# A change to a kernel

A Trainium2 kernel in Tile for eight cores. Each change is traced through the code before it is run; then its result is given, and at the end why.

## The inputs

From the reference program:

~~~python
kernel_name = 'mk_adj_preln_d2_adj_r2_e0e623'
~~~

The reference program's inputs, by name, type and shape, before any split over the cores:

~~~text
x: bfloat16 [3327, 256]
adj: bfloat16 [3327, 3327]
L0_gnn_W_sa: bfloat16 [256, 256]
L0_gnn_a_sa: bfloat16 [1, 512]
L0_gnn_W_gcnb: bfloat16 [256, 256]
L0_gnn_b_gcnb: bfloat16 [256]
L0_gnn_Wa: bfloat16 [1, 512]
L0_gnn_ba: bfloat16 [1]
L0_gnn_Wb: bfloat16 [1, 512]
L0_gnn_bb: bfloat16 [1]
L1_gnn_weight: bfloat16 [256, 256]
L1_gnn_bias: bfloat16 [256]
L1_gnn_node_w: bfloat16 [256, 1]
L1_gnn_edge_w: bfloat16 [256, 256]
~~~

## The kernel

This version passes the check below.

~~~python
import concourse.bass as bass
import numpy as np
from concourse import mybir
from concourse.masks import make_identity
BF = mybir.dt.bfloat16
F32 = mybir.dt.float32
ACT = mybir.ActivationFunctionType
ALU = mybir.AluOpType
AX = mybir.AxisListType
N = 3327
RL = 416
SL = 3328
BIG = 9.0e15
EPS = 1e-5
NR = [128, 128, 128, 32]
OFF = [0, 128, 256, 384]
def input_shard_spec():
    return {}
def kernel(tc, ins, outs):
    nc = tc.nc
    x, adj, out = ins["x"], ins["adj"], outs[0]
    W_sa, a_sa = ins["L0_gnn_W_sa"], ins["L0_gnn_a_sa"]
    W_g, b_g = ins["L0_gnn_W_gcnb"], ins["L0_gnn_b_gcnb"]
    Wa, ba, Wb, bb = ins["L0_gnn_Wa"], ins["L0_gnn_ba"], ins["L0_gnn_Wb"], ins["L0_gnn_bb"]
    W1, b1 = ins["L1_gnn_weight"], ins["L1_gnn_bias"]
    nw, Ew = ins["L1_gnn_node_w"], ins["L1_gnn_edge_w"]
    G = [list(range(8))]
    MM = nc.tensor.matmul
    V, A, P = nc.vector, nc.scalar, nc.gpsimd
    pid = nc.partition_id()
    base = nc.snap(pid * RL)
    with (
        tc.sbuf_pool(name="cst", bufs=1) as cst,
        tc.sbuf_pool(name="wk", bufs=2) as wk,
        tc.psum_pool(name="pb", bufs=2) as pb,
        tc.psum_pool(name="psm", bufs=4) as psm,
    ):
        def big():
            return pb.tile([128, 2, 512], F32, name="big", tag="big")
        def small(shape, dt):
            return psm.tile(shape, dt, name="small", tag="small")
        def sb(shape, dt, name, tag=None):
            return cst.tile(shape, dt, name=name, tag=tag or name)
        ms_scope = tc.manual_schedule(engines={mybir.EngineType.PE, mybir.EngineType.DVE, mybir.EngineType.Activation,
                                               mybir.EngineType.Pool, mybir.EngineType.SP})
        ms_scope.__enter__()
        xl = sb([128, 4, 256], BF, "xl")
        nc.sync.dma_start(out=xl[:, 0:3, :], in_=x[bass.ds(base, 384), :].rearrange("(b q) d -> q b d", b=3))
        qbase = nc.snap(pid * 415 + (pid * 6 + 6) // 7 + 384)
        nc.sync.dma_start(out=xl[0:32, 3, :], in_=x[bass.ds(qbase, 32), :])
        adjb = sb([128, 3, SL], BF, "adjb")
        adjq = sb([128, 832], BF, "adjq")
        def load_adj(b):
            nc.sync.dma_start(out=adjb[:, b, 0:N], in_=adj[bass.ds(base + 128 * b, 128), :])
        def load_adjq():
            for g in range(4):
                n = 832 if g < 3 else 831
                nc.sync.dma_start(out=adjq[32 * g:32 * g + 32, 0:n], in_=adj[bass.ds(qbase, 32), 832 * g:832 * g + n])
        wsx = sb([128, 2, 262], BF, "wsx")
        A.dma_start(out=wsx[:, :, 0:256], in_=W_sa[:, :].rearrange("(a p) k -> p a k", a=2))
        vrow = sb([12, 128], BF, "vrow")
        A.dma_start(out=vrow[8:12, :], in_=a_sa[0, :].rearrange("(r k) -> r k", k=128))
        ew = sb([128, 2, 256], BF, "ew")
        A.dma_start(out=ew[:], in_=Ew[:, :].rearrange("(a p) k -> p a k", a=2))
        nc.sync.dma_start(out=adjb[:, 0, 0:4 * RL], in_=adj[bass.ds(base, 128), 0:4 * RL])
        slot = sb([32, 2], F32, "slot")
        V.memset(slot[:], 1.0)
        spare = nc.inline_tensor(np.array([[1, 0]] * 7 + [[0, 1]], dtype=np.float32))
        nc.sync.dma_start(out=slot[0:1, :], in_=spare[bass.ds(pid, 1), :])
        nc.sync.dma_start(out=adjb[:, 0, 4 * RL:N], in_=adj[bass.ds(base, 128), 4 * RL:N])
        wgx = sb([128, 2, 258], BF, "wgx")
        nc.sync.dma_start(out=wgx[:, :, 0:256], in_=W_g[:, :].rearrange("(a p) k -> p a k", a=2))
        load_adj(1)
        bgr = sb([1, 258], BF, "bgr")
        w1x = sb([128, 2, 258], BF, "w1x")
        b1b = sb([128, 256], BF, "b1b")
        def late_loads(src):
            V.tensor_copy(adjb[0:1, 2, 0:1], src)
            load_adj(2)
            load_adjq()
            nc.sync.dma_start(out=w1x[:, :, 0:256], in_=W1[:, :].rearrange("(a p) k -> p a k", a=2))
            nc.sync.dma_start(out=w1x[:, :, 256:257], in_=nw[:, :].rearrange("(a p) o -> p a o", a=2))
            nc.sync.dma_start(out=b1b[:], in_=b1[:].unsqueeze(0).to_broadcast([128, 256]))
        sra = sb([128, 26], F32, "sra")
        ga = sb([128, 26, 258], BF, "ga")
        hda = sb([128, 26, 258], BF, "hda")
        h1Ta = sb([128, 24, 2, 128], BF, "h1Ta")
        h1Tq = sb([128, 8, 2, 32], BF, "h1Tq")
        supa = sb([128, 26, 258], BF, "supa")
        lga = sb([128, 26], F32, "lga")
        fin = sb([128, 24, 256], BF, "fin")
        finq = sb([32, 8, 256], BF, "finq")
        cc_scope = tc.collective(replica_groups=G, sems=24, shared_outs=[
            sra[:], ga[:], hda[:], h1Ta[:], h1Tq[:], supa[:, :, 0:256], lga[:], fin[:], finq[:]])
        cc = cc_scope.__enter__()
        free_sems = list(cc.sems)
        nhalf = sb([128, 4], F32, "nhalf")
        V.memset(nhalf[:], -0.5)
        scr = sb([128, 1], F32, "scr")
        A.activation(scr[:], nhalf[:, 0:1], ACT.Exp)
        P.dma_start(out=vrow[0:4, :], in_=Wa[0, :].rearrange("(r k) -> r k", k=128))
        P.dma_start(out=vrow[4:8, :], in_=Wb[0, :].rearrange("(r k) -> r k", k=128))
        ident = sb([128, 128], BF, "ident")
        make_identity(nc, ident[:])
        ones = sb([128, 512], BF, "ones")
        V.memset(ones[:], 1.0)
        V.memset(supa[:, :, 256:258], 1.0)
        onesf = sb([128, 128], F32, "onesf")
        V.memset(onesf[:], 1.0)
        identf = sb([128, 128], F32, "identf")
        V.tensor_copy(identf[:], ident[:])
        sel4 = sb([128, 32], BF, "sel4")
        V.tensor_reduce(sel4[:], ident[:].rearrange("p (g i) -> p i g", g=4), axis=AX.X, op=ALU.max)
        rep4 = sb([128, 4, 32], F32, "rep4")
        dupm = sb([128, 1], F32, "dupm")
        V.tensor_scalar(dupm[:], identf[:, 112:113], -1.0e30, None, op0=ALU.mult)
        pr = sb([128, 4, 6], F32, "pr")
        V.memset(pr[:], 0.0)
        lgl = sb([128, 4], F32, "lgl")
        V.memset(lgl[:], 0.0)
        P.dma_start(out=bgr[:, 0:256], in_=b_g[:].unsqueeze(0))
        P.dma_start(out=bgr[:, 256:257], in_=ba[:].unsqueeze(0))
        P.dma_start(out=bgr[:, 257:258], in_=bb[:].unsqueeze(0))
        def warm(n):
            jk = small([128, 512], F32)
            for i in range(n):
                MM(jk[:], lhsT=ones[:, 0:128], rhs=ones[:], start=True, stop=True)
        def send(pairs):
            s = free_sems.pop(0)
            inc = 0
            for dst, src, pat, sizes in pairs:
                inc += cc.remote_dma_broadcast_einops(dst, src, remote_sem=s, repeat=pat, **({"sizes": sizes} if sizes else {}))
            cc.wait_inc(s, inc, acquire=[d for d, _, _, _ in pairs])
        def send_rows(dst, src, b, w):
            if b < 3:
                send([(dst[:, 8 * b:8 * b + 8, 0:w], src[:, b, 0:w], "R q d -> S q R d", None)])
            else:
                send([(dst[:, 24:26, 0:w], src[0:32, 3, 0:w], "R (h p) d -> S (R p) h d", {"h": 2})])
        def send_cols(dst, src):
            send([(dst[:, 0:24].rearrange("q (b R) -> q b R", b=3), src[:, 0:3], "R q b -> S q b R", None),
                  (dst[:, 24:26], src[0:32, 3:4], "R (h p) o -> S (R p) (h o)", {"h": 2})])
        adjT = sb([128, 26, RL], BF, "adjT")
        qc = sb([128, 3, 256], BF, "qc")
        def evac(eng, dst, src):
            (V.tensor_copy if eng is V else A.copy)(dst, src)
        def chunk_group(dst, pick, o, n, eng):
            c0 = 8 * n
            w = min(8, 26 - c0)
            tp = small([128, 8, 128], BF)
            for c in range(c0, c0 + w):
                nc.tensor.transpose(tp[:, c - c0, :], pick(c), ident[:])
            evac(eng, dst[:, c0:c0 + w, o:o + 128], tp[:, :w, :])
        def quad_repeat(src, E_):
            qx = wk.tile([128, 2, 4, 32], BF, name="qx", tag="qx")
            E_.tensor_copy(qx[:], src[:, 384:448].rearrange("p (h k) -> p h k", h=2).unsqueeze(2).to_broadcast([128, 2, 4, 32]))
            return qx
        def quad_transposes(dst, src, qx, eng):
            tp = small([128, 8, 128], BF)
            for e in range(2):
                for b in range(3):
                    nc.tensor.transpose(tp[:, 3 * e + b, :], src[:, 448 * e + 128 * b:448 * e + 128 * b + 128], ident[:])
            for h in range(2):
                nc.tensor.transpose(tp[:, 6 + h, :], qx[:, h].rearrange("p g k -> p (g k)"), ident[:])
            for e in range(2):
                evac(eng, dst[:, 0:24, 384:416].rearrange("p (b g e) i -> p e b g i", b=3, e=2)[:, e],
                              tp[:, 3 * e:3 * e + 3, :].rearrange("p b (g i) -> p b g i", g=4))
            for g in range(4):
                V.tensor_copy(dst[32 * g:32 * g + 32, 24:26, 384:416], tp[32 * g:32 * g + 32, 6:8, 32 * g:32 * g + 32])
        def gather_quads(b, E_):
            av = adjb[:, b, 0:2912].rearrange("p (R i) -> p R i", R=7)
            qv = qc[:, b, :].rearrange("p (h R k) -> p h R k", h=2, R=8)
            E_.tensor_copy(qv[:, :, 0:7, :], av[:, :, 384:416].rearrange("p R (h k) -> p h R k", h=2))
            E_.tensor_copy(qv[:, :, 7, :], adjb[:, b, 3295:3327].rearrange("p (h k) -> p h k", h=2))
            E_.memset(qc[:, b, 112:113], 1.0)
        def adj_group(b, n, eng):
            def pick(c):
                if c < 24:
                    o = (c % 8) * RL + 128 * (c // 8)
                    return adjb[:, b, o:o + 128]
                return qc[:, b, 128 * (c - 24):128 * (c - 24) + 128]
            chunk_group(adjT, pick, OFF[b], n, eng)
        def adj_pairs(b, g, eng):
            o = OFF[b]
            tp = small([128, 8, 128], BF)
            for k in range(6):
                c0 = (2 * g + k % 2) * RL + 128 * (k // 2)
                nc.tensor.transpose(tp[:, k, :], adjb[:, b, c0:c0 + 128], ident[:])
            evac(eng, adjT[:, 0:24, o:o + 128].rearrange("p (b R) q -> p b R q", b=3)[:, :, 2 * g:2 * g + 2, :],
                 tp[:, 0:6, :].rearrange("p (b r) q -> p b r q", b=3))
        def mask_in_place(ap):
            P.tensor_scalar(ap, ap, BIG, -BIG, op0=ALU.mult, op1=ALU.add)
        adjr = sb([128, 832], BF, "adjr")
        def gather_adjq(E_):
            for e in range(2):
                E_.tensor_copy(adjr[:, 448 * e:448 * e + 384], adjq[:, RL * e:RL * e + 384])
            rv = adjr[:, 384:448].rearrange("p (h e k) -> p h e k", h=2, e=2)
            for e in range(2):
                n = 128 if e == 0 else 96
                E_.tensor_copy(rv[:n, :, e, :], adjq[:n, RL * e + 384:RL * e + 416].rearrange("p (h k) -> p h k", h=2))
            E_.tensor_copy(rv[96:128, :, 1, :], adjq[96:128, 799:831].rearrange("p (h k) -> p h k", h=2))
            E_.memset(adjr[96:128, 400:401], 1.0)
        def norm(src, dst, b, mean, rstd):
            nr = NR[b]
            V.tensor_scalar(dst[:nr, b, :], src[:nr, b, :], mean[:nr], rstd[:nr], op0=ALU.subtract, op1=ALU.mult)
        def relu(eng, dst, src):
            if eng is V:
                V.tensor_scalar(dst, src, 0.0, None, op0=ALU.max)
            else:
                A.activation(dst, src, ACT.Relu)
        h0l = sb([128, 4, 256], BF, "h0l")
        h0T = sb([128, 2, RL], BF, "h0T")
        ss = sb([128, 4, 2], F32, "ss")
        nsr = sb([128, 4], F32, "nsr")
        DC = sb([128, 4, 2], F32, "DC")
        gl = sb([128, 4, 258], BF, "gl")
        hdl = sb([128, 4, 258], BF, "hdl")
        vcol = sb([128, 12], BF, "vcol")
        wsT = sb([128, 2, 256], BF, "wsT")
        urep = sb([128, 2, 2, 128], BF, "urep")
        ewT = sb([128, 2, 256], BF, "ewT")
        Mhl = sb([128, 2, 2, 256], BF, "Mhl")
        Mf = sb([128, 2, 256], F32, "Mf")
        def load_m():
            tp = small([128, 2, 2, 128], BF)
            for kc in range(2):
                for a in range(2):
                    nc.tensor.transpose(tp[:, kc, a, :], ew[:, a, 128 * kc:128 * kc + 128], ident[:])
            A.copy(ewT[:], tp[:].rearrange("p k a d -> p k (a d)"))
            yield
            mp = small([128, 2, 256], F32)
            for a in range(2):
                for kc in range(2):
                    MM(mp[:, a, :], lhsT=ewT[:, kc, 128 * a:128 * a + 128], rhs=ewT[:, kc, :], start=(kc == 0), stop=(kc == 1))
            yield
            A.copy(Mf[:], mp[:])
            yield
            P.tensor_copy(Mhl[:, 0], Mf[:])
            P.tensor_tensor(Mhl[:, 1], Mf[:], Mhl[:, 0], op=ALU.subtract)
            yield
        warm(4)
        tw = small([128, 2, 2, 128], BF)
        for kc in range(2):
            for a in range(2):
                nc.tensor.transpose(tw[:, kc, a, :], wsx[:, a, 128 * kc:128 * kc + 128], ident[:])
        A.copy(wsT[:], tw[:].rearrange("p k a d -> p k (a d)"))
        warm(3)
        lm = load_m()
        next(lm)
        vt = small([128, 12], BF)
        nc.tensor.transpose(vt[:], vrow[:], ident[0:12, 0:12])
        warm(1)
        mv0 = sb([128, 4, 2], F32, "mv0")
        rs0 = sb([128, 4, 2], F32, "rs0")
        s0 = sb([128, 4, 6], F32, "s0")
        def bn(b):
            V.bn_stats(s0[:NR[b], b, :], xl[:NR[b], b, :])
        def ag(b):
            V.bn_aggr(mv0[:NR[b], b, :], s0[:NR[b], b, :])
        def ep(b):
            V.tensor_scalar(rs0[:NR[b], b, 1:2], mv0[:NR[b], b, 1:2], EPS, None, op0=ALU.add)
            P.tensor_tensor(rs0[:NR[b], b, 0:1], rs0[:NR[b], b, 1:2], nhalf[:NR[b], 0:1], op=ALU.pow)
        bn(0)
        bn(1)
        ag(0)
        bn(2)
        ep(0)
        ag(1)
        bn(3)
        ep(1)
        ag(2)
        V.tensor_copy(vcol[:], vt[:])
        ep(2)
        ag(3)
        norm(xl, h0l, 0, mv0[:, 0, 0:1], rs0[:, 0, 0:1])
        ep(3)
        P.tensor_tensor(rs0[0:32, 3, 0:1], rs0[0:32, 3, 0:1], slot[:, 0:1], op=ALU.mult)
        up = small([128, 2, 2], F32)
        for a in range(2):
            for kc in range(2):
                MM(up[:, a, :], lhsT=wsT[:, kc, 128 * a:128 * a + 128],
                   rhs=vcol[:, 8:12].rearrange("p (s k) -> p k s", k=2)[:, kc, :], start=(kc == 0), stop=(kc == 1))
        next(lm)
        norm(xl, h0l, 1, mv0[:, 1, 0:1], rs0[:, 1, 0:1])
        def turn_h0(b, eng):
            o, nr = OFF[b], NR[b]
            tp = small([128, 2, 128], BF)
            for a in range(2):
                nc.tensor.transpose(tp[:, a, :nr], h0l[:nr, b, 128 * a:128 * a + 128], ident[:nr, :nr])
            relu(eng, h0T[:, :, o:o + nr], tp[:, :, :nr])
        turn_h0(0, A)
        uv = wsx[:, :, 256:260].rearrange("p a (s t) -> p a s t", t=2)
        V.tensor_copy(uv[:, :, :, 0], up[:])
        vv = vcol[:, 0:8].rearrange("p (w i a) -> p a i w", w=2, i=2)
        V.tensor_copy(wsx[:, :, 260:262], vv[:, :, 1, :])
        V.tensor_tensor(uv[:, :, :, 1], up[:], uv[:, :, :, 0], op=ALU.subtract)
        turn_h0(1, V)
        next(lm)
        adj_pairs(0, 0, A)
        norm(xl, h0l, 2, mv0[:, 2, 0:1], rs0[:, 2, 0:1])
        V.tensor_copy(wgx[:, :, 256:258], vv[:, :, 0, :])
        norm(xl, h0l, 3, mv0[:, 3, 0:1], rs0[:, 3, 0:1])
        P.tensor_copy(urep[:], wsx[:, :, 256:258].unsqueeze(3).to_broadcast([128, 2, 2, 128]))
        next(lm)
        p1, p2 = {}, {}
        def project(b, w):
            o, nr = OFF[b], NR[b]
            t, n, p = ((wsx, 262, p1), (wgx, 258, p2))[w]
            for a in range(2):
                MM(p[b][:nr, 0:n], lhsT=h0T[:, a, o:o + nr], rhs=t[:, a, :], start=(a == 0), stop=(a == 1))
        for b in range(2):
            pp = big()
            p1[b], p2[b] = pp[:, 0, :], pp[:, 1, :]
        def keep(b):
            V.tensor_copy(pr[:NR[b], b, :], p1[b][:NR[b], 256:262])
        def hd(b, eng):
            nr = NR[b]
            if eng is V:
                V.tensor_scalar(hdl[:nr, b, 0:256], p1[b][:nr, 0:256], DC[:nr, b, 1:2], None, op0=ALU.mult)
            else:
                A.activation(hdl[:nr, b, 0:256], p1[b][:nr, 0:256], ACT.Copy, scale=DC[:nr, b, 1:2])
        def g_out(b, eng):
            (V.tensor_copy if eng is V else A.copy)(gl[:NR[b], b, :], p2[b][:NR[b], 0:258])
            if b == 3:
                V.scalar_tensor_tensor(gl[0:1, 3, :], bgr[:], slot[0:1, 1:2], p2[b][0:1, 0:258], op0=ALU.mult, op1=ALU.add)
            send_rows(ga, gl, b, 258)
        project(0, 0)
        project(1, 0)
        turn_h0(2, V)
        turn_h0(3, V)
        adj_pairs(0, 1, A)
        keep(0)
        keep(1)
        p1[2] = small([128, 512], F32)
        p1[3] = small([128, 512], F32)
        project(2, 0)
        project(3, 0)
        keep(2)
        keep(3)
        project(0, 1)
        project(1, 1)
        P.tensor_copy(rep4[:], sel4[:].unsqueeze(1).to_broadcast([128, 4, 32]))
        prv = pr[:, :, 0:4].rearrange("p b (s t) -> p b s t", t=2)
        V.tensor_tensor(ss[:], prv[:, :, :, 0], prv[:, :, :, 1], op=ALU.add)
        V.tensor_scalar(nsr[:], ss[:, :, 1], -0.99, None, op0=ALU.mult)
        send_cols(sra, nsr)
        A.activation(DC[:], ss[:], ACT.Exp, scale=-0.01)
        g_out(0, V)
        g_out(1, V)
        hd(2, A)
        hd(3, A)
        slp = small([128, RL], F32)
        for k in range(4):
            MM(slp[:], lhsT=urep[:, k % 2, k // 2, :], rhs=h0T[:, k % 2, :], start=(k == 0), stop=(k == 3))
        slb = sb([128, RL], F32, "slb")
        A.copy(slb[:], slp[:])
        hd(0, V)
        hd(1, V)
        adj_pairs(0, 2, V)
        adj_pairs(0, 3, V)
        E = sb([128, 26, RL], BF, "E", tag="E")
        def exps(c0, c1):
            for c in range(c0, c1):
                A.activation(E[:, c, :], slb[:], ACT.Exp, bias=sra[:, c:c + 1], scale=-0.99)
        def mins(lo, hi, cs):
            for c0 in cs:
                c1 = min(26, c0 + 4)
                V.tensor_tensor(E[:, c0:c1, lo:hi], E[:, c0:c1, lo:hi], adjT[:, c0:c1, lo:hi], op=ALU.min)
        def rows_agg(acc, lhs, rhs, bs, w, c0=0, c1=26):
            for c in range(c0, c1):
                for n, b in enumerate(bs):
                    MM(acc[n][:, 0:w], lhsT=lhs[:, c, OFF[b]:OFF[b] + 128], rhs=rhs[:, c, 0:w], start=(c == 0), stop=(c == 25))
        def quad_agg(lhs, rhs, w, scale=None):
            qp = small([128, 258], F32)
            for c in range(26):
                g = c % 4
                MM(qp[32 * g:32 * g + 32, 0:w], lhsT=lhs[:, c, 384:416], rhs=rhs[:, c, 0:w], start=(c < 4), stop=(c >= 22),
                   tile_position=(0, 32 * g), skip_group_check=True)
            qs = wk.tile([128, 258], BF, name="qs", tag="qs")
            if scale is None:
                A.copy(qs[:, 0:w], qp[:, 0:w])
            else:
                A.mul(qs[:, 0:w], qp[:, 0:w], scale)
            return qs
        xh = sb([128, 4, 256], F32, "xh")
        t1 = sb([128, 4, 256], F32, "t1")
        cga = sb([128, 4], F32, "cga")
        def gates(b, pt):
            nr = NR[b]
            gt = wk.tile([128, 2], F32, name="gt", tag="gt", bufs=4)
            V.tensor_tensor(gt[:nr], pt[:nr, 256:258], pr[:nr, b, 4:6], op=ALU.add)
            A.activation(gt[:nr], gt[:nr], ACT.Tanh, scale=0.5)
            yield
            V.tensor_scalar(gt[:nr], gt[:nr], 0.5, 0.5, op0=ALU.mult, op1=ALU.add)
            yield
            V.tensor_tensor(cga[:nr, b:b + 1], gt[:nr, 0:1], DC[:nr, b, 0:1], op=ALU.mult)
            if b < 2:
                V.tensor_scalar(t1[:nr, b, :], pt[:nr, 0:256], gt[:nr, 1:2], None, op0=ALU.mult)
            else:
                A.activation(t1[:nr, b, :], pt[:nr, 0:256], ACT.Copy, scale=gt[:nr, 1:2])
            yield
        x1 = sb([128, 4, 256], F32, "x1")
        xb = xh
        h1l = sb([128, 4, 256], BF, "h1l")
        h1T = sb([128, 4, 2, 128], BF, "h1T")
        supl = sb([128, 4, 256], BF, "supl")
        qT = sb([128, 2, RL], BF, "qT")
        def tail(b, px):
            nr = NR[b]
            cs = wk.tile([128, 2], F32, name="cs", tag="cs", bufs=4)
            V.tensor_scalar(cs[:nr, 0:1], px[:nr, 256:257], DC[:nr, b, 0:1], 1e-5, op0=ALU.mult, op1=ALU.add)
            yield
            V.reciprocal(cs[:nr, 0:1], cs[:nr, 0:1])
            yield
            V.tensor_tensor(cs[:nr, 1:2], cs[:nr, 0:1], cga[:nr, b:b + 1], op=ALU.mult)
            yield
            z = t1[:, b, :]
            V.scalar_tensor_tensor(z[:nr], px[:nr, 0:256], cs[:nr, 1:2], t1[:nr, b, :], op0=ALU.mult, op1=ALU.add)
            A.activation(z[:nr], z[:nr], ACT.Tanh, scale=0.5)
            yield
            V.scalar_tensor_tensor(x1[:nr, b, :], z[:nr], 0.5, xh[:nr, b, :], op0=ALU.mult, op1=ALU.add)
            yield
            st = wk.tile([128, 6], F32, name="st", tag="st", bufs=4)
            V.bn_stats(st[:nr], x1[:nr, b, :])
            yield
            mv = wk.tile([128, 2], F32, name="mv", tag="mv", bufs=4)
            V.bn_aggr(mv[:nr], st[:nr])
            yield
            rs = wk.tile([128, 2], F32, name="rs", tag="rs", bufs=4)
            V.tensor_scalar(rs[:nr, 1:2], mv[:nr, 1:2], EPS, None, op0=ALU.add)
            P.tensor_tensor(rs[:nr, 0:1], rs[:nr, 1:2], nhalf[:nr, 0:1], op=ALU.pow)
            yield
            norm(x1, h1l, b, mv[:, 0:1], rs[:, 0:1])
            yield
            tp = small([128, 2, 128], BF)
            for a in range(2):
                nc.tensor.transpose(tp[:, a, :nr], h1l[:nr, b, 128 * a:128 * a + 128], ident[:nr, :nr])
            relu(V if b < 2 else A, h1T[:, b, :, :nr], tp[:, :, :nr])
            if b < 3:
                send([(h1Ta[:, 8 * b:8 * b + 8, :, :], h1T[:, b, :, :], "R p a f -> S p R a f", None)])
            else:
                send([(h1Tq[:], h1T[:, 3, :, 0:32], "R p a f -> S p R a f", None)])
            yield
            P.tensor_tensor(xb[:nr, b, :], x1[:nr, b, :], b1b[:nr], op=ALU.add)
            yield
        def step(n, *gens):
            for _ in range(n):
                for g in gens:
                    next(g)
        def sup_of(b):
            nr = NR[b]
            sp = small([128, 257], F32)
            for a in range(2):
                MM(sp[:nr, :], lhsT=h1T[:, b, a, :nr], rhs=w1x[:, a, 0:257], start=(a == 0), stop=(a == 1))
            A.copy(supl[:nr, b, :], sp[:nr, 0:256])
            A.copy(lgl[:nr, b:b + 1], sp[:nr, 256:257])
        def sup_send(b):
            send_rows(supa, supl, b, 256)
        def q_of(b, eng):
            nr, o = NR[b], OFF[b]
            qp = small([128, 2, 128], F32)
            for a1 in range(2):
                for k in range(4):
                    MM(qp[:, a1, :nr], lhsT=Mhl[:, k // 2, k % 2, 128 * a1:128 * a1 + 128], rhs=h1T[:, b, k % 2, :nr], start=(k == 0), stop=(k == 3))
            evac(eng, qT[:, :, o:o + nr], qp[:, :, :nr])
        ems = {}
        mxs, nmx = {}, {}
        TAG = {0: "ga", 1: "hda", 2: "adjT"}
        def em_of(b):
            if b not in ems:
                full = {0: [128, 26, 129], 1: [128, 26, 129], 2: [128, 26, 208]}[b]
                t = sb(full, F32, "em%d" % b, tag=TAG[b])
                ems[b] = t[:].rearrange("p c k -> p (c k)")
                mxs[b] = wk.tile([128, 7], F32, name="mx", tag="mx", bufs=3)
                nmx[b] = 0
            return ems[b]
        def scores_gen(b, kb, halves=True):
            em, mx = em_of(b), mxs[b]
            def part():
                nmx[b] += 1
                return mx[:, nmx[b] - 1:nmx[b]]
            o = OFF[b]
            if kb < 3:
                ep = big()
                for h in range(2):
                    for a in range(2):
                        MM(ep[:, h, :].rearrange("p (R q) -> p R q", R=4), lhsT=qT[:, a, o:o + 128],
                           rhs=h1Ta[:, 8 * kb + 4 * h:8 * kb + 4 * h + 4, a, :], start=(a == 0), stop=(a == 1))
                    yield
                av = adjb[:, b, :].rearrange("p (R i) -> p R i", R=8)[:, :, 128 * kb:128 * kb + 128]
                for h0, h1 in (((0, 1), (1, 2)) if halves else ((0, 2),)):
                    V.tensor_tensor_reduce(
                        em[:, 1024 * kb + 512 * h0:1024 * kb + 512 * h1].rearrange("p (R q) -> p R q", q=128),
                        ep[:, h0:h1, :].rearrange("p h (R q) -> p (h R) q", R=4), av[:, 4 * h0:4 * h1],
                        scale=1.0, scalar=-0.5 * BIG, op0=ALU.add, op1=ALU.max, accum_out=part())
                    yield
            else:
                ep = small([128, 256], F32)
                for h in range(2):
                    for a in range(2):
                        MM(ep[:, 128 * h:128 * h + 128].rearrange("p (R k) -> p R k", R=8), lhsT=qT[:, a, o:o + 128],
                           rhs=h1Tq[:, :, a, 16 * h:16 * h + 16], start=(a == 0), stop=(a == 1))
                V.tensor_tensor_reduce(em[:, 3072:3328], ep[:], qc[:, b, :],
                                       scale=1.0, scalar=-0.5 * BIG, op0=ALU.add, op1=ALU.max, accum_out=part())
        def scores(b, kb):
            for _ in scores_gen(b, kb, False):
                pass
        pT = None
        ps = {}
        def probs(b):
            nm = wk.tile([128, 1], F32, name="nm", tag="nm", bufs=4)
            V.tensor_reduce(nm[:], mxs[b][:, 0:nmx[b]], axis=AX.X, op=ALU.max, negate=True)
            p = wk.tile([128, SL], BF, name="p", tag="p")
            for lo, hi in ((0, 1024), (1024, 2048), (2048, 3328)):
                A.activation(p[:, lo:hi], ems[b][:, lo:hi], ACT.Exp, bias=nm[:])
            ps[b] = p
        def turn(b, n, eng):
            chunk_group(pT, lambda c: ps[b][:, 128 * c:128 * c + 128], OFF[b], n, eng)
        emq = sb([128, 832], F32, "emq")
        mxq = sb([128, 2], F32, "mxq")
        pq = sb([128, 832], BF, "pq")
        def quad_scores():
            ep = [small([128, 512], F32), small([128, 512], F32)]
            for e in range(2):
                for a in range(2):
                    for g in range(4):
                        MM(ep[e][32 * g:32 * g + 32, 0:384].rearrange("p (b q) -> p b q", b=3), lhsT=qT[:, a, 384:416],
                           rhs=h1Ta[:, :, a, :].rearrange("p (b R) q -> p b R q", b=3)[:, :, 2 * g + e, :], start=(a == 0), stop=(a == 1),
                           tile_position=(0, 32 * g), skip_group_check=True)
            for h in range(2):
                for a in range(2):
                    for g in range(4):
                        MM(ep[0][32 * g:32 * g + 32, 384 + 32 * h:416 + 32 * h].rearrange("p (e k) -> p e k", e=2), lhsT=qT[:, a, 384:416],
                           rhs=h1Tq[:, 2 * g:2 * g + 2, a, 16 * h:16 * h + 16], start=(a == 0), stop=(a == 1),
                           tile_position=(0, 32 * g), skip_group_check=True)
            for n, (lo, hi) in enumerate(((0, 448), (448, 832))):
                V.tensor_tensor_reduce(emq[:, lo:hi], ep[n][:, 0:hi - lo], adjr[:, lo:hi], scale=1.0, scalar=-0.5 * BIG,
                                       op0=ALU.add, op1=ALU.max, accum_out=mxq[:, n:n + 1])
            m = wk.tile([128, 1], F32, name="m", tag="m", bufs=4)
            V.tensor_reduce(m[:], mxq[:], axis=AX.X, op=ALU.max)
            yield
            mt = small([1, 128], F32)
            nc.tensor.transpose(mt[:], m[:], identf[:])
            mg = wk.tile([1, 32], F32, name="mg", tag="mg")
            V.tensor_reduce(mg[:], mt[:].rearrange("o (g i) -> o i g", g=4), axis=AX.X, op=ALU.max, negate=True)
            mr = wk.tile([1, 4, 32], F32, name="mr", tag="mr")
            P.tensor_copy(mr[:], mg[:].unsqueeze(1).to_broadcast([1, 4, 32]))
            yield
            mb = small([128, 1], F32)
            MM(mb[:], lhsT=mr[:].rearrange("o g i -> o (g i)"), rhs=onesf[0:1, 0:1], start=True, stop=True)
            nm = wk.tile([128, 1], F32, name="nm", tag="nm", bufs=4)
            A.copy(nm[:], mb[:])
            yield
            zq = wk.tile([128, 1], F32, name="zq", tag="zq")
            A.activation(pq[:], emq[:], ACT.Exp, bias=nm[:], accum_out=zq[:])
            yield
            zr = small([128, 1], F32)
            MM(zr[:], lhsT=rep4[:].rearrange("p g i -> p (g i)"), rhs=zq[:], start=True, stop=True)
            V.tensor_scalar(rzq[:], zr[:], 1e-30, None, op0=ALU.max)
            V.reciprocal(rzq[:], rzq[:])
            yield
        rzq = sb([128, 1], F32, "rzq")
        natz = sb([128, 4], F32, "natz")
        def node_softmax():
            P.tensor_tensor(lga[:, 24:25], lga[:, 24:25], dupm[:], op=ALU.add)
            m = wk.tile([128, 1], F32, name="m", tag="m", bufs=4)
            V.tensor_reduce(m[:], lga[:], axis=AX.X, op=ALU.max)
            yield
            mt = small([1, 128], F32)
            nc.tensor.transpose(mt[:], m[:], identf[:])
            m1 = wk.tile([1, 1], F32, name="m1", tag="m1")
            V.tensor_reduce(m1[:], mt[:], axis=AX.X, op=ALU.max)
            yield
            mb = small([128, 1], F32)
            MM(mb[:], lhsT=onesf[0:1, :], rhs=m1[:], start=True, stop=True)
            nm = wk.tile([128, 1], F32, name="nm", tag="nm", bufs=4)
            A.mul(nm[:], mb[:], -1.0)
            yield
            ex = wk.tile([128, 26], F32, name="ex", tag="ex")
            zs = wk.tile([128, 1], F32, name="zs", tag="zs")
            A.activation(ex[:], lga[:], ACT.Exp, bias=nm[:], accum_out=zs[:])
            A.activation(natz[:], lgl[:], ACT.Exp, bias=nm[:])
            yield
            zp = small([128, 1], F32)
            MM(zp[:], lhsT=onesf[:], rhs=zs[:], start=True, stop=True)
            rz = wk.tile([128, 1], F32, name="rz", tag="rz")
            V.reciprocal(rz[:], zp[:])
            V.tensor_scalar(natz[:], natz[:], rz[:], None, op0=ALU.mult)
            yield
        of = sb([128, 4, 256], BF, "of")
        def finish(b, po):
            nr = NR[b]
            if b < 3:
                f = wk.tile([128, 2], F32, name="f", tag="f", bufs=4)
                V.tensor_scalar(f[:nr, 0:1], po[:nr, 256:257], 1e-30, None, op0=ALU.max)
                V.reciprocal(f[:nr, 0:1], f[:nr, 0:1])
                V.tensor_tensor(f[:nr, 1:2], f[:nr, 0:1], natz[:nr, b:b + 1], op=ALU.mult)
                f = f[:nr, 1:2]
            else:
                f = natz[:nr, 3:4]
            V.scalar_tensor_tensor(of[:nr, b, :], po[:nr, 0:256], f, xb[:nr, b, :], op0=ALU.mult, op1=ALU.add)
            if b < 3:
                send([(fin[:, 8 * b:8 * b + 8, :], of[:, b, :], "R q d -> S q R d", None)])
            else:
                send([(finq[:], of[0:32, 3, :], "R q d -> S q R d", None)])
        def store(b):
            if b < 3:
                nc.sync.dma_start(out=out[0:2912, :].rearrange("(R i) d -> i R d", R=7)[128 * b:128 * b + 128], in_=fin[:, 8 * b:8 * b + 7, :])
                nc.sync.dma_start(out=out[2912 + 128 * b:2912 + 128 * b + 128, :], in_=fin[:, 8 * b + 7, :])
            else:
                nc.sync.dma_start(out=out[0:2912, :].rearrange("(R i) d -> i R d", R=7)[384:416], in_=finq[:, 0:7, :])
                nc.sync.dma_start(out=out[3296:3327, :], in_=finq[1:32, 7, :])
        pos = {}
        def out_agg(b, c0=0, c1=26):
            if b not in pos:
                pos[b] = small([128, 258], F32)
            for c in range(c0, c1):
                MM(pos[b][:, 0:257], lhsT=pT[:, c, OFF[b]:OFF[b] + 128], rhs=supa[:, c, 0:257], start=(c == 0), stop=(c == 25))
        f2 = sb([128, 2], F32, "f2")
        def half2(lo, hi):
            po = small([128, 258], F32)
            for c in range(26):
                MM(po[:, 0:hi - lo], lhsT=pT[:, c, 256:384], rhs=supa[:, c, lo:hi], start=(c == 0), stop=(c == 25))
            if hi == 257:
                V.tensor_scalar(f2[:, 0:1], po[:, 128:129], 1e-30, None, op0=ALU.max)
                V.reciprocal(f2[:, 0:1], f2[:, 0:1])
                V.tensor_tensor(f2[:, 1:2], f2[:, 0:1], natz[:, 2:3], op=ALU.mult)
            h = slice(lo, lo + 128)
            V.scalar_tensor_tensor(of[:, 2, h], po[:, 0:128], f2[:, 1:2], xb[:, 2, h], op0=ALU.mult, op1=ALU.add)
            send([(fin[:, 16:24, h], of[:, 2, h], "R q d -> S q R d", None)])
        def combine(qs, w):
            cp = small([128, 258], F32)
            MM(cp[0:32, 0:w], lhsT=sel4[:], rhs=qs[:, 0:w], start=True, stop=True)
            return cp
        def masks(b):
            mask_in_place(adjb[:, b, 0:4 * RL])
            mask_in_place(adjb[:, b, 4 * RL:N])
            mask_in_place(qc[:, b, :])
            P.memset(qc[:, b, 112:113], -BIG)
        adj_group(1, 0, V)
        pp = big()
        p2[2], p2[3] = pp[:, 0, :], pp[:, 1, :]
        project(2, 1)
        project(3, 1)
        g_out(2, V)
        g_out(3, V)
        V.tensor_copy(hdl[:, :, 256:258], DC[:, :, 1:2].to_broadcast([128, 4, 2]))
        V.tensor_scalar(hdl[0:1, 3, 256:258], hdl[0:1, 3, 256:258], slot[0:1, 0:1], None, op0=ALU.mult)
        for b in range(4):
            send_rows(hda, hdl, b, 258)
        adj_group(1, 1, V)
        exps(0, 16)
        tacc = big()
        tac = [tacc[:, 0, :], tacc[:, 1, :]]
        rows_agg(tac, adjT, ga, (0, 1), 258, 0, 8)
        adj_group(1, 2, V)
        gather_quads(0, V)
        gather_quads(1, V)
        rows_agg(tac, adjT, ga, (0, 1), 258, 8, 16)
        adj_group(0, 3, V)
        adj_group(1, 3, V)
        late_loads(E[0:1, 6, 0:1])
        exps(16, 26)
        rows_agg(tac, adjT, ga, (0, 1), 258, 16, 26)
        for b in range(4):
            P.tensor_scalar(xh[:NR[b], b, :], xl[:NR[b], b, :], 1.0, 0.5, op0=ALU.mult, op1=ALU.add)
        masks(0)
        masks(1)
        gather_quads(2, P)
        gather_adjq(P)
        qx = quad_repeat(adjr, P)
        mins(0, 256, range(0, 26, 4))
        xacc = big()
        xac = [xacc[:, 0, :], xacc[:, 1, :]]
        rows_agg(xac, E, hda, (0, 1), 257, 0, 16)
        adj_group(2, 0, V)
        adj_group(2, 1, V)
        rows_agg(xac, E, hda, (0, 1), 257, 16, 18)
        g0, g1 = gates(0, tac[0]), gates(1, tac[1])
        step(1, g0, g1)
        quad_transposes(adjT, adjr, qx, V)
        adj_group(2, 3, V)
        step(2, g0, g1)
        rows_agg(xac, E, hda, (0, 1), 257, 18, 22)
        adj_group(2, 2, A)
        rows_agg(xac, E, hda, (0, 1), 257, 22, 26)
        mq = iter(range(0, 26, 4))
        def more_mins(n):
            mins(256, 416, [c for _, c in zip(range(n), mq)])
        more_mins(3)
        masks(2)
        mask_in_place(adjr[:])
        P.memset(adjr[96:128, 400:401], -BIG)
        t0, t1_ = tail(0, xac[0]), tail(1, xac[1])
        step(4, t0, t1_)
        more_mins(1)
        ta2 = small([128, 258], F32)
        rows_agg([ta2], adjT, ga, (2,), 258)
        step(4, t0, t1_)
        tq = quad_agg(adjT, ga, 258)
        more_mins(2)
        step(1, t0, t1_)
        more_mins(1)
        xa2 = small([128, 258], F32)
        rows_agg([xa2], E, hda, (2,), 257, 0, 12)
        tq = combine(tq, 258)
        step(1, t0)
        rows_agg([xa2], E, hda, (2,), 257, 12, 16)
        step(1, t1_)
        step(1, t0, t1_)
        g2 = gates(2, ta2)
        step(1, g2)
        g3 = gates(3, tq)
        step(1, g3)
        step(2, g2, g3)
        rows_agg([xa2], E, hda, (2,), 257, 16, 26)
        t2 = tail(2, xa2)
        step(4, t2)
        xq = quad_agg(E, hda, 257)
        q_of(0, A)
        q_of(1, A)
        xq = combine(xq, 257)
        tl = tail(3, xq)
        step(2, t2)
        step(1, tl)
        step(1, t2)
        step(1, tl)
        step(1, t2)
        step(2, tl)
        pT = sb([128, 26, RL], BF, "pT", tag="E")
        step(1, t2)
        sup_of(0)
        sup_of(1)
        sg = scores_gen(0, 0)
        step(3, sg)
        step(1, tl)
        sg2 = scores_gen(0, 1)
        step(1, sg2)
        step(1, t2)
        step(1, tl)
        step(1, sg2)
        step(2, tl)
        step(1, sg)
        step(1, tl)
        q_of(2, A)
        sup_of(2)
        step(1, tl)
        step(2, sg2)
        scores(0, 2)
        q_of(3, A)
        sup_of(3)
        send_cols(lga, lgl)
        sup_send(0)
        sup_send(1)
        scores(0, 3)
        probs(0)
        sup_send(2)
        sup_send(3)
        nsm = node_softmax()
        scores(1, 0)
        next(nsm)
        step(1, t2, tl)
        scores(1, 1)
        scores(1, 3)
        next(nsm)
        scores(1, 2)
        turn(0, 0, A)
        probs(1)
        qg = quad_scores()
        next(qg)
        scores(2, 0)
        next(nsm)
        next(nsm)
        scores(2, 1)
        turn(0, 1, A)
        next(qg)
        scores(2, 3)
        scores(2, 2)
        out_agg(0, 0, 8)
        next(nsm)
        next(qg)
        turn(0, 2, A)
        turn(0, 3, A)
        next(qg)
        qx = quad_repeat(pq, P)
        probs(2)
        out_agg(0, 8, 16)
        turn(1, 0, V)
        out_agg(0, 16, 26)
        turn(1, 1, V)
        next(qg)
        finish(0, pos[0])
        store(0)
        turn(1, 2, V)
        turn(1, 3, V)
        out_agg(1, 0, 8)
        quad_transposes(pT, pq, qx, V)
        out_agg(1, 8, 26)
        finish(1, pos[1])
        turn(2, 0, A)
        turn(2, 1, V)
        turn(2, 2, A)
        turn(2, 3, V)
        store(1)
        half2(128, 257)
        half2(0, 128)
        store(2)
        finish(3, combine(quad_agg(pT, supa, 256, rzq[:]), 256))
        store(3)
        cc_scope.__exit__(None, None, None)
        ms_scope.__exit__(None, None, None)
~~~

## The check

Each version is built for the chip and then run in the instruction-level simulator with its race detector on. The run must end, and the outputs must be finite and agree with the reference within bounds. A version can fail by a data race, a semaphore race, a deadlock, NaN or inf, wrong values, a read of memory that it has not written, or a refusal by the build. The simulator fills memory that was never written with NaN and refuses most reads of bytes that still belong to an earlier tile. Tile gives a tile its slot at its first write; tiles of one tag take their slots in the order in which the code first writes them, while other ready work may be reordered; a deadlock over slots is found when the kernel is built.

## Change 1, to the kernel above

~~~diff
--- before.py
+++ after.py
@@ -1,6 +1,8 @@
 import concourse.bass as bass
 import numpy as np
 from concourse import mybir
+from concourse.libnrt import PhysicalAddress
+from concourse.replica_groups import get_dma_mask_from_physical, logical_to_physical_core_id
 from concourse.masks import make_identity
 BF = mybir.dt.bfloat16
 F32 = mybir.dt.float32
@@ -600,8 +602,6 @@
             V.scalar_tensor_tensor(of[:nr, b, :], po[:nr, 0:256], f, xb[:nr, b, :], op0=ALU.mult, op1=ALU.add)
             if b < 3:
                 send([(fin[:, 8 * b:8 * b + 8, :], of[:, b, :], "R q d -> S q R d", None)])
-            else:
-                send([(finq[:], of[0:32, 3, :], "R q d -> S q R d", None)])
         def store(b):
             if b < 3:
                 nc.sync.dma_start(out=out[0:2912, :].rearrange("(R i) d -> i R d", R=7)[128 * b:128 * b + 128], in_=fin[:, 8 * b:8 * b + 7, :])
@@ -626,7 +626,6 @@
                 V.tensor_tensor(f2[:, 1:2], f2[:, 0:1], natz[:, 2:3], op=ALU.mult)
             h = slice(lo, lo + 128)
             V.scalar_tensor_tensor(of[:, 2, h], po[:, 0:128], f2[:, 1:2], xb[:, 2, h], op0=ALU.mult, op1=ALU.add)
-            send([(fin[:, 16:24, h], of[:, 2, h], "R q d -> S q R d", None)])
         def combine(qs, w):
             cp = small([128, 258], F32)
             MM(cp[0:32, 0:w], lhsT=sel4[:], rhs=qs[:, 0:w], start=True, stop=True)
@@ -803,8 +802,25 @@
         store(1)
         half2(128, 257)
         half2(0, 128)
+        finish(3, combine(quad_agg(pT, supa, 256, rzq[:]), 256))
+        ms_scope.__exit__(None, None, None)
+        rows_sem, quad_sem = free_sems.pop(0), free_sems.pop(0)
+        for arm in tc.SwitchCoreId([mybir.EngineType.Pool]):
+            first = arm.logical - arm.logical % 8
+            phys = [logical_to_physical_core_id(first + k, arm.node_id_4) for k in range(8)]
+            masks_to = [get_dma_mask_from_physical(k, phys[0]) for k in phys]
+            total = sum(k.bit_count() for k in masks_to)
+            me = arm.logical % 8
+            root = PhysicalAddress.from_phys(phys[0], node_id=arm.node_id_4)
+            def to_root(dst, src, sem):
+                cc.remote_dma(dst, src, remote_sem=sem, pid=root.pnc, routing_id=root.rid, dma_engine_mask=masks_to[me])
+            to_root(fin[:, 16 + me, 128:256], of[:, 2, 128:256], rows_sem)
+            to_root(fin[:, 16 + me, 0:128], of[:, 2, 0:128], rows_sem)
+            if me == 0:
+                cc.wait_inc(rows_sem, 2 * total, acquire=[fin[:]])
+            to_root(finq[:, me, :], of[0:32, 3, :], quad_sem)
+            if me == 0:
+                cc.wait_inc(quad_sem, total, acquire=[finq[:]])
         store(2)
-        finish(3, combine(quad_agg(pT, supa, 256, rzq[:]), 256))
         store(3)
         cc_scope.__exit__(None, None, None)
-        ms_scope.__exit__(None, None, None)
~~~

### Trace

1. The hunks in order.
 - Imports: `PhysicalAddress`, `get_dma_mask_from_physical` and `logical_to_physical_core_id` are added; no buffer.
 - `finish`: the `else` arm that broadcast `of[0:32, 3, :]` into `finq` is removed, with its semaphore and its wait.
 - `half2`: the broadcast of `of[:, 2, h]` into `fin[:, 16:24, h]` is removed, with its semaphore and its wait.
 - Tail: `finish(3, ...)` moves before `store(2)`; `ms_scope.__exit__` moves before the new code; two semaphores are popped. A `SwitchCoreId` on Pool sends three pieces per core to `phys[0]`, and the waits stand under `if me == 0`. `store(2)`, `store(3)` and the collective exit follow. No tile is added.

2. Semaphore supply. Does `free_sems` run out of its 24? The sends are: `send_cols(sra, nsr)` 1, `ga` 4 (total 5), `hda` 4 (9), `h1Ta`/`h1Tq` 4 (13), `lga` 1 (14), `supa` 4 (18), and `fin` blocks 0 and 1 (20). Before the change, `half2` twice and quad finish made 23. After it, `rows_sem` is the 21st and `quad_sem` the 22nd. This closes within `sems=24`.

3. The moved finish. `finish(3, combine(quad_agg(pT, supa, 256, rzq[:]), 256))` reads `pT[:, c, 384:416]`, written by `quad_transposes(pT, pq, qx, V)` long before. It also reads `rzq`, written in the last `next(qg)`, and `natz[:nr, 3:4]`. It writes `of[:nr, 3, :]` with `nr = 32`, exactly what the quad send reads. It sits after both `half2` calls, as before; only `store(2)` now follows it. The small-tag order is unchanged: two `half2` accumulators, then the quad accumulator, then the combine. Closed by the unchanged order of those first writes.

4. Shapes and indices of the new sends. For `me = 0`, `fin[:, 16 + me, 128:256]` is slot 16, 128 partitions by 128 columns of BF, and `of[:, 2, 128:256]` has the same shape. For `me = 3` it is slot 19; for `me = 7` slot 23. The second call covers columns 0 to 127. Together the eight senders cover `fin[:, 16:24, :]` on the root without overlap. `finq[:, me, :]` is 32 by 256, source `of[0:32, 3, :]` likewise; the slots 0 to 7 fill `finq`. Operands are SBUF on both ends, which a DMA may address.

5. Counts at the root. Could a wait be met by the wrong increments? `total = sum(k.bit_count() for k in masks_to)` sums the engine masks of all eight senders. `rows_sem` gets two sends per core, and the wait is `2 * total`. `quad_sem` gets one per core, and the wait is `total`. If a send raises the semaphore once per masked engine, each wait passes only when every piece has landed. The body of `remote_dma` is not printed, so the per-engine count rests on that reading. The Trainium skill's page "DMA: Bandwidth & Descriptors" warns that an intermediate value does not say which bytes have landed; here only the full sums are waited for, and rows and quad have separate semaphores. No early pass is visible.

6. Deadlock at the root. Each non-root arm issues three sends with no wait. Core 0 issues its two row sends, waits for all rows, then sends its own quad and waits. Senders do not depend on core 0's later quad send, so no cycle forms. Pool has earlier work, `P.tensor_copy` in `quad_repeat` among it, already issued. Closed by `if me == 0` around both waits.

7. Ordering of sources and stores on the root. `of[:, 2, h]` is written by VectorE in `half2` and read by the Pool-issued send; this is a tile dependency that Tile turns into a wait. `store(2)` on the sync queue reads `fin[:, 16:23, :]` and `fin[:, 23, :]`, which follow `acquire=[fin[:]]`; `store(3)` follows `acquire=[finq[:]]`. The wide `fin[:]` acquire also covers slots 0 to 15, whose readers are `store(0)` and `store(1)`, earlier in the code. On core 0 the chain holds.

8. Now cores 1 to 7. Who writes `fin[:, 16:24, :]` there? Search by name: `finish` sends `fin[:, 8*b : 8*b+8]` for `b < 3`, but it is called only with b = 0, 1 and 3. That fills slots 0 to 15. `half2` formerly filled slots 16 to 23 on every core through the pattern `"R q d -> S q R d"`, and that line is removed. The new `to_root` names only `pid=root.pnc, routing_id=root.rid`, so the bytes land on `phys[0]`. There is no memset of `fin`. On core 3, for example, slots 16 to 23 have no writer at all: core 3's own row goes to slot 19 of the root.

9. The same question for `finq`. Its only writer was the removed `else` branch. The replacement `to_root(finq[:, me, :], of[0:32, 3, :], quad_sem)` writes the root's copy. On cores 1 to 7 no line writes `finq`.

10. Do those cores read the bytes? `store(2)` and `store(3)` stand after the `for arm` body, at function level, with no test on `me`. So core 3 executes `in_=fin[:, 16:23, :]`, `in_=fin[:, 23, :]`, `in_=finq[:, 0:7, :]` and `in_=finq[1:32, 7, :]`. The simulator's fill makes them NaN. Core 3's rows 256 to 415 of each of the first seven groups of 416 become NaN in its `out`, and so do rows 3168 to 3326 of the last group. Nothing later overwrites them.

11. Could `out` be one tensor shared by the cores, so that the root's data wins? All cores issue the same stores with no order among them, so a shared `out` would leave NaN racing with the root's values. With one `out` per core, seven copies hold NaN. The line that says which cores' outputs are compared is not printed; if only core 0's copy mattered and NaN moved by a DMA went unremarked, the change would survive. The surrounding code is careful never to touch unwritten bytes, as `V.memset(pr[:], 0.0)` and the `n = 96` cut in `gather_adjq` show.

12. Weighing. Semaphore supply, counts, shapes and the root's ordering close. The unwritten `fin[:, 16:24, :]` and `finq` on seven cores are certain on every schedule, and reach an output through plain DMAs. The unfilled memory being NaN, the likeliest first sign is NaN in an output of a non-root core; a refusal of the read as unwritten is the nearest alternative. The remaining chance rests on the check looking only at the root's copy.

Verdict before the run: it produces NaN or inf (chance of passing: 36 in 100).

### Result

The version read memory that it had not written, or went out of bounds.

~~~text
concourse.bass_interp.WorkerFailure: Worker process crashed during simulation: 5 (exit code 1), 7 (exit code 1)
Worker 5 raised RuntimeError: Attempt to read data for sbuf tensor fin_227 (id: 24) accessed memory that's uninitialized
(The other workers' errors are in this exception's `raised`, and on stderr.)
~~~

## Why change 1 failed

Another version passed the same check. Against the failing version:

~~~diff
--- before.py
+++ after.py
@@ -805,7 +805,7 @@
         finish(3, combine(quad_agg(pT, supa, 256, rzq[:]), 256))
         ms_scope.__exit__(None, None, None)
         rows_sem, quad_sem = free_sems.pop(0), free_sems.pop(0)
-        for arm in tc.SwitchCoreId([mybir.EngineType.Pool]):
+        for arm in tc.SwitchCoreId([mybir.EngineType.Pool, mybir.EngineType.SP]):
             first = arm.logical - arm.logical % 8
             phys = [logical_to_physical_core_id(first + k, arm.node_id_4) for k in range(8)]
             masks_to = [get_dma_mask_from_physical(k, phys[0]) for k in phys]
@@ -817,10 +817,10 @@
             to_root(fin[:, 16 + me, 128:256], of[:, 2, 128:256], rows_sem)
             to_root(fin[:, 16 + me, 0:128], of[:, 2, 0:128], rows_sem)
             if me == 0:
-                cc.wait_inc(rows_sem, 2 * total, acquire=[fin[:]])
+                cc.wait_inc(rows_sem, 2 * total, acquire=[fin[:, 16:24, :]])
+                store(2)
             to_root(finq[:, me, :], of[0:32, 3, :], quad_sem)
             if me == 0:
                 cc.wait_inc(quad_sem, total, acquire=[finq[:]])
-        store(2)
-        store(3)
+                store(3)
         cc_scope.__exit__(None, None, None)
~~~

`half2` used to push block 2 to every core with `"R q d -> S q R d"`, and the `else` of `finish` did the same for `finq`. The change sends both only to `phys[0]`. After that, on the seven other cores `fin` slots 16 to 23 and `finq` have no writer: `finish` is called with 0, 1 and 3, and fills only slots 0 to 15.

`store(2)` and `store(3)` stand after the `for arm` body, so every core runs them. `store(2)` reads `fin[:, 16:23, :]` and `fin[:, 23, :]`. No other line reads those slots. `store(0)` and `store(1)`, the other readers of `fin`, read slots 0 to 15, which the broadcasts still fill, and they stand unchanged in the version that passed. So the read that worker 5 reports on `fin_227` is this one. The semaphore cannot stand in for the data: `cc.wait_inc` only declares a count, and here only in the root's arm. The join pads the other arms' counts up to the root's, so `store(2)` goes ahead on the other cores although nothing was written into those slots.

The rule comes from the message: the simulator refuses a plain DMA's read of uninitialised SBUF memory. The repair moves both stores under `if me == 0` (with `SP`, the stores' queue, in the switch). That cures the read, since only the receiver reads.

On a chip (not run) the seven cores would store whatever bytes lay there. Whether that harms depends on whether `out` is shared between cores, which is not printed.

The trace in hindsight. The cause was right (steps 8 to 10); the predicted symptom was not. Step 10, "The simulator's fill makes them NaN", and step 12, "the likeliest first sign is NaN in an output of a non-root core": the read itself was refused, which step 12 named as the nearest alternative. Step 6, "waits for all rows, then sends its own quad": `cc.wait_inc` executes nothing, so core 0's quad send is not held; later uses of `fin` are. Its no-cycle result stands. The counts recompute: 18 sends before `fin`, 20 after blocks 0 and 1, 22 popped. Step 5 rested on the unprinted `remote_dma`. Step 11's doubt is settled in part: the passing version leaves those rows to the root. The second fault, `finq`, is absent there too, as `store(3)` is under `if me == 0`.

To carry over. When a broadcast to all cores becomes a send to one root, look for every later read of the receive buffer and check that it runs only on the core that now receives.
